# A change to a kernel

A Trainium2 kernel in Tile for eight cores. Each change is traced through the code before it is run; then its result is given, and at the end why.

## The reference

~~~python
import numpy as np
import jax
import jax.numpy as jnp
def _softmax(x, axis=-1):
    return jax.nn.softmax(x, axis=axis)
def _gelu(x):
    return jax.nn.gelu(x, approximate=True)
def _silu(x):
    return jax.nn.silu(x)
def _sigmoid(x):
    return jax.nn.sigmoid(x)
def _layernorm(x, axis=-1, eps=1e-5):
    m = jnp.mean(x, axis=axis, keepdims=True)
    v = jnp.var(x, axis=axis, keepdims=True)
    return (x - m) / jnp.sqrt(v + eps)
def _scatter_add(tgt, idx, src, axis=0):
    return tgt.at[idx].add(src)
def _segment_sum(src, seg, n):
    return jax.ops.segment_sum(src, seg, n)
kernel_name = 'mk_conv_preact_d2_conv_nhwc32_3b29c3'
def setup_float32(seed: int = 0):
    np.random.seed(seed)
    _w = jnp.asarray
    def _rec_inputs():
        import jax
        import jax.numpy as jnp
        _gk = jax.random.key(0)
        x = -7.109e-05 + 0.9999 * jax.random.normal(jax.random.fold_in(_gk, 1), (8, 512, 512, 32), jnp.float32)
        return x
    x = _rec_inputs()
    def _L0_conv_setup():
        import jax, jax.numpy as jnp
        import numpy as np
        B, H, Wd, C = (8, 512, 512, 32)
        MODES = 32
        key = jax.random.key(0)
        k1, k2 = jax.random.split(key)
        x = jax.random.normal(k1, (B, H, Wd, C), dtype=jnp.float32)
        scale = (2.0 / (C + C)) ** 0.5
        W = jax.random.normal(k2, (MODES, MODES, C, C), dtype=jnp.float32) * scale
        return {'x': x, 'W': W}
    _L0_conv_all = _L0_conv_setup()
    _L0_conv_in = {k: v for k, v in _L0_conv_all.items() if k in ('W', )}
    del _L0_conv_all
    def _L1_conv_setup():
        import jax, jax.numpy as jnp
        import numpy as np
        from jax import lax
        K = 5
        PAD = K - 1
        PAD_L = PAD // 2
        PAD_R = PAD - PAD_L
        def _mvcnn_down(inputs, w, b):
            kernel = jnp.transpose(w[:, :, 0, :], (1, 0, 2))
            def conv_row(x):
                return lax.conv_general_dilated(x, kernel, window_strides=(1,), padding=[(PAD_L, PAD_R)], dimension_numbers=('NWC', 'WIO', 'NWC'))
            rows = jnp.transpose(inputs, (1, 0, 2, 3))
            def step(carry, row):
                x = row + carry
                r = jax.nn.relu(conv_row(x) + b)
                return (r, r)
            init = jnp.zeros_like(rows[0])
            _, out_rows = lax.scan(step, init, rows)
            return jnp.transpose(out_rows, (1, 0, 2, 3))
        key = jax.random.key(0)
        k1, k2 = jax.random.split(key)
        B, H, W, C = (16, 256, 256, 32)
        inputs = jax.random.normal(k1, (B, H, W, C), dtype=jnp.float32)
        w = jax.random.normal(k2, (C, K, 1, C), dtype=jnp.float32) * 0.05
        b = jnp.zeros((C,), dtype=jnp.float32)
        return {'inputs': inputs, 'w': w, 'b': b}
    _L1_conv_all = _L1_conv_setup()
    _L1_conv_in = {k: v for k, v in _L1_conv_all.items() if k in ('w', 'b', )}
    del _L1_conv_all
    return {
        "x": x,
        "L0_conv_W": _L0_conv_in["W"],
        "L1_conv_w": _L1_conv_in["w"],
        "L1_conv_b": _L1_conv_in["b"],
    }
def reference_float32(x, L0_conv_W, L1_conv_w, L1_conv_b):
    import jax
    import jax.numpy as jnp
    def _L0_conv_ref(x, W):
        import jax, jax.numpy as jnp
        import numpy as np
        B, H, Wd, C = (8, 512, 512, 32)
        MODES = 32
        modes = W.shape[0]
        h, w = (x.shape[1], x.shape[2])
        xf = jnp.fft.rfft2(x, axes=(1, 2))
        low = xf[:, :modes, :modes, :]
        out_low = jnp.einsum('bxyc,xycd->bxyd', low, W.astype(xf.dtype))
        out_f = jnp.pad(out_low, ((0, 0), (0, xf.shape[1] - modes), (0, xf.shape[2] - modes), (0, 0)))
        return jnp.fft.irfft2(out_f, s=(h, w), axes=(1, 2))
    def _L1_conv_ref(inputs, w, b):
        import jax, jax.numpy as jnp
        import numpy as np
        from jax import lax
        K = 5
        PAD = K - 1
        PAD_L = PAD // 2
        PAD_R = PAD - PAD_L
        def _mvcnn_down(inputs, w, b):
            kernel = jnp.transpose(w[:, :, 0, :], (1, 0, 2))
            def conv_row(x):
                return lax.conv_general_dilated(x, kernel, window_strides=(1,), padding=[(PAD_L, PAD_R)], dimension_numbers=('NWC', 'WIO', 'NWC'))
            rows = jnp.transpose(inputs, (1, 0, 2, 3))
            def step(carry, row):
                x = row + carry
                r = jax.nn.relu(conv_row(x) + b)
                return (r, r)
            init = jnp.zeros_like(rows[0])
            _, out_rows = lax.scan(step, init, rows)
            return jnp.transpose(out_rows, (1, 0, 2, 3))
        return _mvcnn_down(inputs, w, b)
    def _gn(v, G=16, eps=1e-5):
        B_, H_, W_, C_ = v.shape
        g = v.reshape(B_, H_, W_, G, C_ // G)
        m = jnp.mean(g, axis=(1, 2, 4), keepdims=True)
        s = jnp.var(g, axis=(1, 2, 4), keepdims=True)
        return ((g - m) / jnp.sqrt(s + eps)).reshape(v.shape)
    def _ln_c(v, eps=1e-6):
        m = jnp.mean(v, axis=-1, keepdims=True)
        s = jnp.var(v, axis=-1, keepdims=True)
        return (v - m) / jnp.sqrt(s + eps)
    def _ln_t(v, eps=1e-5):
        m = jnp.mean(v, axis=-1, keepdims=True)
        s = jnp.var(v, axis=-1, keepdims=True)
        return (v - m) / jnp.sqrt(s + eps)
    def _to_tokens(v):
        B_, H_, W_, C_ = v.shape
        return v.reshape(B_, H_ * W_, C_)
    def _from_tokens(t, like):
        return t.reshape(like.shape)
    x = x + _L0_conv_ref(_gn(x), L0_conv_W)
    x = x + _L1_conv_ref(_gn(x), L1_conv_w, L1_conv_b)
    return x
_drawn_inputs = setup_float32
def setup_float32(seed=0):
    import zlib
    import numpy as np
    out = dict(_drawn_inputs(seed))
    spreads = {'L1_conv_b': (0.0, 0.1)}
    factors = {}
    for name, (base, spread) in spreads.items():
        noise = np.random.default_rng([zlib.crc32(name.encode()), seed]).standard_normal(out[name].shape)
        drawn = base * np.exp(spread * noise) if base else spread * noise
        out[name] = jnp.asarray(drawn.astype(out[name].dtype))
    for name, factor in factors.items():
        out[name] = (out[name] * factor).astype(out[name].dtype)
    return out
def setup_inputs():
    return {k: jnp.asarray(v).astype(jnp.bfloat16) for k, v in setup_float32(0).items()}
def reference(**inputs):
    out = reference_float32(**{k: v.astype(jnp.float32) for k, v in inputs.items()})
    return jax.tree.map(lambda v: v.astype(jnp.bfloat16), out)
~~~

## The kernel

This version passes the check below.

~~~python
import numpy as np
import ml_dtypes
from concourse import mybir
import concourse.bass as bass
from concourse.libnrt import logical_to_physical_core_id, get_dma_mask_from_physical
BF = mybir.dt.bfloat16
FP = mybir.dt.float32
ALU = mybir.AluOpType
ACTF = mybir.ActivationFunctionType
ET = mybir.EngineType
H = 512
N = 512 * 512
CR = 4
NCH = H // CR
RING = 4
SLOTS = 5
ND = 8
UR = 32
TB = 16
DEPTH = 2
EPS = 1e-5
def input_shard_spec():
    return {
        "x": (("core_a", "core_b", "hbm"), None, None, None),
        "L0_conv_W": (("core_a", "core_b", "hbm"), None, None, None),
    }
def _consts():
    b16 = ml_dtypes.bfloat16
    k = np.arange(32)
    t = np.arange(512)
    ang = 2 * np.pi * ((t[:, None] * k[None, :]) % 512) / 512.0
    cos, sin = np.cos(ang), np.sin(ang)
    F = np.stack([cos, -sin], -1).reshape(4, 128, 64).transpose(1, 0, 2)
    Gre = np.stack([cos, -sin], -1)
    Gim = np.stack([sin, cos], -1)
    G = np.stack([Gre, Gim], 1).reshape(4, 128, 2, 64).transpose(1, 0, 2, 3)
    a = np.where(k == 0, 1.0, 2.0) / N
    Rt = np.concatenate([(cos * a).T, (sin * a).T], 0)
    Rt = Rt.reshape(64, 64, 2, 4).transpose(2, 0, 1, 3).reshape(128, 256)
    E = np.stack([cos, -sin], -1).reshape(512, 64).T
    E2 = np.zeros((128, 2, 512))
    E2[:64, 0] = E
    E2[64:, 1] = E
    I = np.eye(128)
    c = np.arange(128) % 32
    D = (c[:, None] == c[None, :]).astype(float)
    A = (c[:, None] // 2 == c[None, :] // 2).astype(np.float32) / (2.0 * N)
    J = np.zeros((128, 64))
    J[2 * k + 1, 2 * k] = -1.0
    J[2 * k, 2 * k + 1] = 1.0
    cb = lambda v: np.ascontiguousarray(v.reshape(v.shape[0], -1)).astype(b16)
    return cb(I), cb(E2), np.concatenate([cb(F), cb(G), cb(D), cb(J)], 1), cb(Rt), A
def kernel(tc, ins, outs):
    nc = tc.nc
    x, W, cw, cbias = ins["x"], ins["L0_conv_W"], ins["L1_conv_w"], ins["L1_conv_b"]
    out = outs[0]
    PE, ACT, DVE, SP, g = nc.tensor, nc.scalar, nc.vector, nc.sync, nc.gpsimd
    ost = nc.alloc_sbuf_tensor("ost", [128, RING, 512], BF)
    rcv = [nc.alloc_sbuf_tensor(f"rcv{i}", [128, 7, 512], BF) for i in range(SLOTS)]
    ready = nc.alloc_semaphore("ready")
    sent = [nc.alloc_semaphore(f"sent{i}") for i in range(RING)]
    arrive = [nc.alloc_semaphore(f"arrive{i}") for i in range(SLOTS)]
    credit = [nc.alloc_semaphore(f"credit{i}") for i in range(SLOTS)]
    csent = nc.alloc_semaphore("csent")
    stored = nc.alloc_semaphore("stored")
    dsem = tc.alloc_semaphore("dsem", fresh=True)
    i_np, e2_np, big_np, rt_np, f32_np = _consts()
    i_d = nc.inline_tensor(i_np, "ci")
    e2_d = nc.inline_tensor(e2_np, "ce2")
    big_d = nc.inline_tensor(big_np, "cbig")
    rt_d = nc.inline_tensor(rt_np, "crt")
    f32_d = nc.inline_tensor(f32_np, "cf32")
    import contextlib
    with contextlib.ExitStack() as st:
        cpool = st.enter_context(tc.sbuf_pool(name="const", bufs=1))
        xpool = st.enter_context(tc.sbuf_pool(name="x", bufs=1))
        E2t = cpool.tile([128, 1024], BF, name="E2")
        E2 = E2t[:].rearrange("p (a b) -> p a b", a=2)
        I_t = cpool.tile([128, 128], BF, name="I")
        I = I_t[:]
        ones_t = cpool.tile([128, 128], BF, name="ones")
        ones = ones_t[:]
        W3 = cpool.tile([128, 3, 128], BF, name="W3")
        kapD = cpool.tile([128, 128], BF, name="kapD")
        bb = cpool.tile([128, 1], BF, name="bb")
        bf = cpool.tile([128, 1], FP, name="bf")
        sm = [cpool.tile([128, 8], FP, name=f"sm{i}") for i in range(4)]
        sct = cpool.tile([128, 24], FP, name="sct")
        sc = [sct[:, i:i + 1] for i in range(24)]
        S2 = cpool.tile([128, 128], BF, name="S2")
        hib = cpool.tile([128, 1], BF, name="hib")
        uL = [cpool.tile([128, 68 + TB], BF, name=f"uL{i}") for i in range(2)]
        uR = [cpool.tile([128, 68 + TB], BF, name=f"uR{i}") for i in range(2)]
        epool = st.enter_context(tc.sbuf_pool(name="early", bufs=1))
        xbt = [epool.tile([128, 4096], BF, name="xb0")]
        rrp = st.enter_context(tc.sbuf_pool(name="rr", bufs=2))
        ptmp = tc.sbuf_pool(name="tmpc", bufs=1)
        flat = lambda t: t.rearrange("p a b -> p (a b)")
        wmine = flat(rcv[4][:, 0:2])
        Wn = flat(rcv[4][:, 4:6])
        Ysb = flat(rcv[4][0:64, 2:4])
        XB = [flat(rcv[i][:, 2:4]).rearrange("p (a b c d) -> p a b c d", a=4, b=32, c=4) for i in (3, 1)]
        junk = rcv[3][:, 4]
        Yd = rcv[2][:, 4].rearrange("p (a b c) -> p a b c", a=8, b=32)
        Agg, diag, onesf = [rcv[2][:, i, 0:256].bitcast(FP) for i in range(3)]
        Z = flat(ost[:]).rearrange("p (r k c) -> p r k c", r=2, k=32)
        xt = {}
        xv = x[0].rearrange("(hc h) w c -> hc h (w c)", h=128)
        x0p = [xpool.tile([128, 8192], BF, name=f"x0p{i}") for i in range(2)]
        for wc in range(4):
            xt[0, wc] = x0p[wc // 2][:, (wc % 2) * 4096:(wc % 2) * 4096 + 4096]
            for hc in range(1, 4):
                xt[hc, wc] = xpool.tile([128, 4096], BF, name=f"x{hc}_{wc}")[:]
        def xblk(hc, q):
            return xt[hc, q // 32][:, (q % 32) * 128:(q % 32 + 1) * 128]
        tp_ = ptmp.__enter__()
        big = tp_.tile([128, 256], BF, name="big")[:]
        bg2 = flat(rcv[0][:, 0:2])[:, 0:big_np.shape[1] - 256]
        Rt = tp_.tile([128, 256], BF, name="Rt")
        F = big[:, 0:256].rearrange("p (a b) -> p a b", a=4)
        G = bg2[:, 0:512].rearrange("p (a r b) -> p a r b", a=4, r=2)
        DJ = rcv[0][:, 3, 0:192]
        D = DJ[:, 0:128]
        J = DJ[:, 128:192]
        wq = W3[:].rearrange("p a b -> p (a b)")[:, 0:160]
        M3 = rcv[0][:, 2, 0:384].rearrange("p (a b) -> p a b", a=3)
        short = [flat(rcv[3][:, 5:7]), flat(rcv[1][:, 0:2])]
        def load(wc, hc):
            SP.dma_start(out=xt[hc, wc], in_=xv[hc, :, wc * 4096:(wc + 1) * 4096])
        pW = tc.sbuf_pool(name="pW", bufs=1, side="right")
        pWp = pW.__enter__()
        Wsb = [pWp.tile([128, 8, 512], BF, name=f"Wsb{i}") for i in range(2)]
        pa = tc.sbuf_pool(name="pa", bufs=1)
        pap = pa.__enter__()
        SP.dma_start(out=big, in_=big_d[:, 0:256])
        def loads(wc):
            for hc in range(4):
                load(wc, hc)
            if wc == 0:
                SP.dma_start(out=bg2[:, 0:512], in_=big_d[:, 256:768])
                SP.dma_start(out=I, in_=i_d[:, :])
            if wc == 3:
                SP.dma_start(out=Agg, in_=f32_d[:, :])
                SP.dma_start(out=DJ, in_=big_d[:, 768:])
        loads(0)
        st.enter_context(tc.manual_schedule(engines={ET.Pool}))
        g.dma_start(out=Wn, in_=W[:, :, :, :].rearrange("k x c d -> (k x) (c d)"))
        for k in range(4):
            g.dma_start(out=wq[32 * k:32 * k + 32, :], in_=cw.rearrange("i k o c -> i (k o c)"))
            g.dma_start(out=bb[32 * k:32 * k + 32, :], in_=cbias.rearrange("(c o) -> c o", o=1))
        za = ACT.partition_id() >> 4
        zs = SP.partition_id() >> 4
        pid = SP.partition_id()
        st.enter_context(tc.manual_schedule(engines={ET.PE, ET.Activation, ET.DVE}))
        def grp(name, i):
            e = str(i.ins.engine)
            other = {"EngineType.Activation": "EngineType.DVE", "EngineType.DVE": "EngineType.Activation"}[e]
            tc.declare_no_dep(i.ins, group=name + other, reason="disjoint parts")
            tc.add_to_no_dep_group(name + e, i.ins)
        DVE.memset(ones, 1.0)
        for i in range(4):
            DVE.memset(sm[i][:], 0.0)
        for t in uL + uR:
            DVE.memset(t[:], 0.0)
        eps = sc[23]
        DVE.memset(eps, EPS)
        ACT.activation(sc[22], eps, ACTF.Sqrt)
        for i in (3, 1):
            DVE.memset(flat(rcv[i][:, 2:4]), 0.0)
        m3q = [lambda: DVE.memset(M3.rearrange("p a b -> p (a b)"), 0.0), lambda: DVE.tensor_copy(out=bf[:], in_=bb[:])]
        for sh in (-1, 0, 1):
            for ri in range(4):
                for ro in range(4):
                    k = 4 * sh + ri - ro + 2
                    if 0 <= k < 5:
                        m3q.append(lambda sh=sh, ri=ri, ro=ro, k=k: DVE.tensor_copy(out=M3[32 * ri:32 * ri + 32, sh + 1, 32 * ro:32 * ro + 32], in_=wq[32 * ri:32 * ri + 32, 32 * k:32 * k + 32]))
        psX = tc.psum_pool(name="psX", bufs=1)
        ppx = psX.__enter__()
        X = ppx.tile([128, 8, 64], FP, name="X")
        SS = ppx.tile([128, 2], FP, name="st")
        psA = tc.psum_pool(name="psA", bufs=1)
        pp = psA.__enter__()
        state = {"ss": True, "x": True}
        def ssmm(s):
            for j in range(8):
                PE.matmul(SS[:, 0:1], lhsT=s[:, j * 128:(j + 1) * 128], rhs=ones[:, 0:1], start=state["ss"], stop=True, skip_group_check=True)
                state["ss"] = False
        uw = pap.tile([128, 1024], BF, name="sq", bufs=4)[:, 0:512]
        DVE.memset(uw, 0.0)
        wt = pp.tile([128, 16, UR], FP, name="xtp")
        for i in range(10):
            PE.matmul(wt[:].rearrange("p a b -> p (a b)"), lhsT=ones, rhs=uw, start=True, stop=True, skip_group_check=True)
        def stage2(wc, Z, mid={}):
            PE.matmul(SS[0:32, 1:2], lhsT=Z[:, 0, 0, :], rhs=ones[:, 0:1], start=False, stop=True, skip_group_check=True)
            for gg in range(8):
                if gg in mid:
                    mid[gg]()
                for ri in range(2):
                    PE.matmul(X[:, gg, :], lhsT=Z[:, ri, 4 * gg:4 * gg + 4, :].rearrange("p a b -> p (a b)"), rhs=G[:, wc, ri, :],
                              start=state["x"], stop=True, skip_group_check=True)
                    state["x"] = False
        nvar1, s1, is1, Nm = sc[2:6]
        V1, m1 = sct[:, 0:2], sc[1]
        st1 = None
        def norm1_stats():
            nonlocal st1
            DVE.tensor_copy(out=sm[0][:, 0:1], in_=SS[:, 0:1])
            DVE.tensor_copy(out=sm[0][0:32, 1:2], in_=SS[0:32, 1:2])
            st1 = ppx.tile([128, 2], FP, name="st")
            PE.matmul(st1[:], lhsT=Agg[:], rhs=sm[0][:, 0:2], start=True, stop=True)
        xb0 = xbt[0][:].rearrange("p (r q) -> p r q", q=128)
        def xtr(bk):
            t = pp.tile([128, 16, UR], FP, name="xtp")
            for i in range(16):
                q = 16 * bk + i
                PE.matmul(t[:, i], lhsT=xblk(0, q), rhs=I[:, 0:UR], start=(i == 0), stop=True, skip_group_check=True)
            return t
        def xte(bk, t):
            ACT.copy(xb0[:, :, 16 * bk:16 * bk + 16].rearrange("p r q -> p q r"), t[:])
        xtsteps = {(1, 1): 0, (1, 2): 1, (1, 3): 2, (2, 1): 3, (2, 2): 4, (2, 3): 5, (3, 1): 6, (3, 2): 7}
        pendz, pends = None, None
        for wc in range(4):
            zt = [pp.tile([128, 8, 64], FP, name="z", bufs=5) for _ in range(4)]
            for hc in range(4):
                def zmm(c0):
                    for c in range(c0, c0 + 8):
                        PE.matmul(zt[c // 8][:, c % 8, :], lhsT=xt[hc, wc][:, c::32], rhs=F[:, hc, :], start=(hc == 0 and c % 8 == 0), stop=True, skip_group_check=True)
                last = wc == 3 and hc == 3
                def sq(qt):
                    s = pap.tile([128, 1024], BF, name="sq", bufs=4)[:] if qt < 2 else short[qt - 2]
                    src = xt[hc, wc][:, qt * 1024:(qt + 1) * 1024]
                    if qt == 1 or (qt == 3 and not last):
                        ACT.activation(s, src, ACTF.Square)
                    else:
                        DVE.tensor_tensor(out=s, in0=src, in1=src, op=ALU.mult)
                    return s
                def add(a, b):
                    DVE.tensor_tensor(out=a, in0=a, in1=b, op=ALU.add)
                if (wc, hc) in ((1, 3), (2, 1), (2, 2), (2, 3)):
                    for f in m3q[:6]:
                        f()
                    del m3q[:6]
                if wc == 0 and hc == 3:
                    DVE.transpose(out=wmine.rearrange("p (x d) -> p d x", d=32), in_=Wn.rearrange("p (c d) -> p d c", d=32))
                sqs = [sq(qt) for qt in range(4)]
                if not last:
                    add(sqs[0], sqs[2])
                    add(sqs[1], sqs[3])
                    if (wc, hc) != (3, 2):
                        g.tensor_tensor(out=sqs[0], in0=sqs[0], in1=sqs[1], op=ALU.add)
                    zmm(0)
                    zmm(8)
                    if hc == 0 and wc < 3:
                        loads(wc + 1)
                    zmm(16)
                    zmm(24)
                    if (wc, hc) in xtsteps:
                        bk = xtsteps[wc, hc]
                        xte(bk, xtr(bk))
                    if pends is not None:
                        ssmm(pends)
                    pends = sqs[0]
                    if (wc, hc) == (3, 2):
                        ssmm(sqs[0])
                        ssmm(sqs[1])
                else:
                    for c0 in range(0, 32, 8):
                        zmm(c0)
                if last:
                    def evac(b):
                        src = zt[b][:].rearrange("p c (k r) -> p r k c", r=2)
                        dst = Z[:, :, :, 8 * b:8 * b + 8]
                        if b != 2:
                            grp("Zw", ACT.copy(dst, src))
                        else:
                            grp("Zw", DVE.tensor_copy(out=dst, in_=src))
                    for b in range(4):
                        evac(b)
                    ACT.copy(Rt[0:1, 0:1], eps[0:1])
                    ACT.copy(E2t[0:1, 0:1], eps[0:1])
                    SP.dma_start(out=Rt[:], in_=rt_d[:, :])
                    SP.dma_start(out=E2t[:], in_=e2_d[:, :])
                    for s in sqs:
                        ssmm(s)
                    stage2(wc, Z, {4: norm1_stats})
                else:
                    if pendz is not None and hc == 0:
                        stage2(*pendz)
                        pendz = None
                    if hc == 3:
                        for b in range(4):
                            src = zt[b][:].rearrange("p c (k r) -> p r k c", r=2)
                            dst = Z[:, :, :, 8 * b:8 * b + 8]
                            if b % 2 == 0:
                                ACT.copy(dst, src)
                            else:
                                DVE.tensor_copy(out=dst, in_=src)
                        pendz = (wc, Z)
        with tc.collective(replica_groups=[list(range(8))], shared_outs=[t[:] for t in Wsb], sems=2) as cc:
            recv = cc.sems
            g.keepalive_nop([g.lower_ap(xt[3, 3])])
            for i in range(2):
                cc.remote_dma_broadcast_einops(Wsb[i][:], wmine[:, 512 * i:512 * i + 512], remote_sem=recv[i], repeat="R p f -> S p R f")
            for i in range(2):
                cc.wait_inc(recv[i], 16, acquire=[Wsb[i][:]])
        DVE.tensor_copy(out=V1, in_=st1[:])
        DVE.scalar_tensor_tensor(out=nvar1, in0=m1, scalar=m1, in1=V1[:, 0:1], op0=ALU.mult, op1=ALU.subtract)
        ACT.activation(is1, nvar1, ACTF.Sqrt, bias=eps, scale=-1.0)
        DVE.tensor_scalar(out=Nm, in0=m1, scalar1=float(N), scalar2=None, op0=ALU.mult)
        DVE.reciprocal(out=s1, in_=is1)
        psA.__exit__(None, None, None)
        psB = tc.psum_pool(name="psB", bufs=1)
        pp = psB.__enter__()
        def bank():
            return pp.tile([128, 512], FP, name="b", bufs=6)
        def warm(n):
            t = bank()
            for i in range(n):
                PE.matmul(t[:, 0:128], lhsT=ones, rhs=ones, start=True, stop=True, skip_group_check=True)
        warm(17)
        for hf in range(2):
            for j in range(4):
                q = slice(32 * j, 32 * j + 32)
                src = X[q, 4 * hf:4 * hf + 4].rearrange("p g (k r) -> p (g k) r", r=2)
                dst = XB[hf][q, :, :, j, :].rearrange("p g k r -> p (g k) r")
                if j % 2 == 0:
                    grp("XBw", DVE.tensor_scalar(out=dst, in0=src, scalar1=s1[q], scalar2=None, op0=ALU.mult))
                else:
                    grp("XBw", ACT.activation(dst, src, ACTF.Copy, scale=s1[q]))
            if hf == 0:
                i_ = DVE.tensor_scalar(out=XB[0][0:32, 0, 0, 0, 0:1], in0=X[0:32, 0, 0:1], scalar1=Nm[0:32], scalar2=s1[0:32], op0=ALU.subtract, op1=ALU.mult)
                tc.add_to_no_dep_group("XBwEngineType.DVE", i_.ins)
        pa.__exit__(None, None, None)
        pd = tc.sbuf_pool(name="pd", bufs=1)
        pdp = pd.__enter__()
        P = [pdp.tile([128, 8, 128], BF, name=f"P{i}") for i in range(4)]
        for t in P:
            g.memset(t[:].rearrange("p a b -> p (a b)"), 0.0)
        DVE.memset(onesf, 1.0)
        def extract(t, dst, b, eng, j, gn):
            q = slice(32 * j, 32 * j + 32)
            s = t[q].rearrange("p (g k f e) -> p g k f e", g=2, k=8, f=4)[:, :, :, j, :]
            d = dst[q, :, 16 * b:16 * b + 16].rearrange("p k (g e) -> p g k e", e=8)
            if eng == "A":
                grp(gn, ACT.copy(d, s))
            else:
                grp(gn, DVE.tensor_copy(out=d, in_=s))
        Ydf = Yd.rearrange("p k y r -> p k (y r)")
        Yx = [bank() for _ in range(4)]
        for hx in range(2):
            for hf in range(2):
                for b in range(2 * hx, 2 * hx + 2):
                    for i in range(2):
                        for kg in range(4 * hf, 4 * hf + 4):
                            gg = 2 * b + i
                            PE.matmul(Yx[b][:, i * 256 + kg * 32:i * 256 + kg * 32 + 32], lhsT=Wsb[hf][:, gg, (kg - 4 * hf) * 128:(kg - 4 * hf + 1) * 128],
                                      rhs=XB[hx][:, gg % 4, 4 * kg:4 * kg + 4].rearrange("p a b c -> p (a b c)"), start=True, stop=True, skip_group_check=True)
        for b in range(4):
            for j in range(4):
                extract(Yx[b], Ydf, b, "DADA"[j], j, "Ydw")
        pW.__exit__(None, None, None)
        pdT = tc.sbuf_pool(name="pT", bufs=1, side="right")
        pdTp = pdT.__enter__()
        T = pdTp.tile([128, 64, 128], BF, name="T")
        XDp = bank()
        for hf in range(2):
            xbv = XB[hf].rearrange("p g (k f) y r -> p k f g (y r)", f=4)
            for j in range(4):
                PE.matmul(XDp[32 * j:32 * j + 32, :].rearrange("p (k g e) -> p k g e", g=8, e=8)[:, :, 4 * hf:4 * hf + 4], lhsT=D[:, 32 * j:32 * j + 32],
                          rhs=xbv[:, :, j], start=True, stop=True, skip_group_check=True)
        Yp = [bank(), bank()]
        for kg in range(8):
            PE.matmul(Yp[kg // 4][0:64, 128 * (kg % 4):128 * (kg % 4) + 128], lhsT=Yd[:, kg].rearrange("p y r -> p (y r)"), rhs=I, start=True, stop=True, skip_group_check=True)
        Yf = Ysb
        grp("Yf", ACT.copy(Yf[:, 0:512], Yp[0][0:64]))
        y2 = Yd.rearrange("p k y r -> p (k y r)")
        xd2 = XDp[:]
        S = sm[1]
        DVE.scalar_tensor_tensor(out=S[0:32, 4:5], in0=y2[0:32, 0:1], scalar=0.5 / N, in1=y2[0:32, 0:1], op0=ALU.mult, op1=ALU.mult)
        DVE.scalar_tensor_tensor(out=S[0:32, 5:6], in0=y2[0:32, 1:2], scalar=-0.5 / N, in1=y2[0:32, 1:2], op0=ALU.mult, op1=ALU.mult)
        DVE.tensor_copy(out=S[0:32, 6:7], in_=y2[0:32, 0:1])
        grp("Yf", DVE.tensor_copy(out=Yf[:, 512:1024], in_=Yp[1][0:64]))
        DVE.scalar_tensor_tensor(out=junk, in0=y2, scalar=2.0 / N, in1=y2, op0=ALU.mult, op1=ALU.mult, accum_out=S[:, 2:3])
        DVE.scalar_tensor_tensor(out=junk[0:32, 0:64], in0=y2[0:32, 0:64], scalar=-1.5 / N, in1=y2[0:32, 0:64], op0=ALU.mult, op1=ALU.mult, accum_out=S[0:32, 3:4])
        DVE.scalar_tensor_tensor(out=junk, in0=xd2, scalar=4.0 / N, in1=y2, op0=ALU.mult, op1=ALU.mult, accum_out=S[:, 0:1])
        def hot(n):
            for i in range(n):
                PE.matmul(X[:].rearrange("p a b -> p (a b)"), lhsT=ones, rhs=E2t[:, 0:512], start=True, stop=True, skip_group_check=True)
        hot(2)
        def pstage(b):
            t = bank()
            for i in range(8):
                d = 8 * b + i
                for k in range(2):
                    PE.matmul(t[32 * k:32 * k + 32, 64 * i:64 * i + 64], lhsT=Yf[:, d::32], rhs=I[0:64, 0:64] if k % 2 == 0 else J[0:64, :],
                              start=True, stop=True, skip_group_check=True)
            ACT.copy(P[b][0:64, :, 0:64], t[0:64].rearrange("p (a b) -> p a b", b=64))
            (DVE if b < 2 else g).tensor_copy(out=P[b][64:128, :, 64:128], in_=P[b][0:64, :, 0:64])
        def tstage(b, eng):
            t = bank()
            for i in range(2):
                d = 2 * b + i
                PE.matmul(t[:, 256 * i:256 * i + 256], lhsT=P[d // 8][:, d % 8, :], rhs=Rt[:], start=True, stop=True, skip_group_check=True)
            dst = T[:].rearrange("p q (r d) -> p d (q r)", d=32)[:, 2 * b:2 * b + 2]
            src = t[:].rearrange("p (d e) -> p d e", d=2)
            if eng == "D":
                grp("Tw", DVE.tensor_copy(out=dst, in_=src))
            else:
                grp("Tw", ACT.copy(dst, src))
        def unit0(b, eng):
            t = bank()[:].rearrange("p (q r) -> p q r", r=UR)
            xs = xb0[:, :, 16 * b:16 * b + 16].rearrange("p r q -> p q r")
            if eng == "A":
                i_ = PE.matmul(t, lhsT=I, rhs=xs, start=True, stop=True, skip_group_check=True)
                for e in ("Activation", "DVE"):
                    tc.declare_no_dep(i_.ins, group="xbwEngineType." + e, reason="disjoint parts")
            for i in range(0, 16, 2):
                PE.matmul(t[:, i:i + 2], lhsT=T[:, 8 * b + i // 2, :], rhs=E2[:, :, 0:UR], start=(eng == "D" and i == 0), stop=True, skip_group_check=True)
            if eng == "A":
                grp("xbw", ACT.activation(xs, t, ACTF.Identity, bias=kap))
            else:
                grp("xbw", DVE.scalar_tensor_tensor(out=xs, in0=t, scalar=kap, in1=xs, op0=ALU.add, op1=ALU.add))
        V = sm[2]
        w1, w2, m2, var2, s2, is2, bs, nbs, kap = sc[6:15]
        X_ = mybir.AxisListType.X
        pstage(0)
        pstage(1)
        DVE.scalar_tensor_tensor(out=junk[0:32, 0:64], in0=xd2[0:32, 0:64], scalar=-2.0 / N, in1=y2[0:32, 0:64], op0=ALU.mult, op1=ALU.mult, accum_out=S[0:32, 1:2])
        hot(2)
        tstage(0, "A")
        tstage(1, "D")
        tstage(2, "A")
        tstage(3, "D")
        st2 = ppx.tile([128, 8], FP, name="st")
        PE.matmul(st2[:, 0:7], lhsT=Agg, rhs=S[:, 0:7], start=True, stop=True)
        pstage(2)
        tstage(4, "A")
        tstage(5, "D")
        DVE.tensor_reduce(out=V[:, 0:1], in_=st2[:, 0:2], axis=X_, op=ALU.add)
        DVE.tensor_reduce(out=V[:, 1:2], in_=st2[:, 2:6], axis=X_, op=ALU.add)
        DVE.tensor_copy(out=V[:, 2:3], in_=st2[:, 6:7])
        DVE.scalar_tensor_tensor(out=w1, in0=V[:, 0:1], scalar=is1, in1=nvar1, op0=ALU.mult, op1=ALU.subtract)
        DVE.scalar_tensor_tensor(out=w2, in0=V[:, 2:3], scalar=V[:, 2:3], in1=V[:, 1:2], op0=ALU.mult, op1=ALU.subtract)
        DVE.tensor_scalar(out=var2, in0=w1, scalar1=w2, scalar2=0.0, op0=ALU.subtract, op1=ALU.max)
        tstage(6, "A")
        pstage(3)
        tstage(7, "D")
        ACT.activation(is2, var2, ACTF.Sqrt, bias=eps)
        DVE.tensor_tensor(out=m2, in0=m1, in1=V[:, 2:3], op=ALU.add)
        tstage(8, "A")
        tstage(9, "D")
        g.tensor_scalar(out=diag, in0=I, scalar1=is2, scalar2=None, op0=ALU.mult)
        DVE.reciprocal(out=s2, in_=is2)
        g.tensor_tensor(out=bs, in0=bf[:], in1=is2, op=ALU.mult)
        g.tensor_tensor(out=kap, in0=bs, in1=m2, op=ALU.subtract)
        g.tensor_scalar(out=nbs, in0=bf[:], scalar1=is2, scalar2=-1.0, op0=ALU.mult, op1=ALU.mult)
        tstage(10, "A")
        tstage(11, "A")
        tstage(12, "D")
        tstage(13, "A")
        tstage(14, "D")
        tstage(15, "A")
        inv = ppx.tile([128, 128], FP, name="st")
        PE.matmul(inv[:], lhsT=onesf, rhs=diag, start=True, stop=True)
        vv = sm[3]
        DVE.tensor_scalar(out=hib[:], in0=kap, scalar1=-1.0, scalar2=None, op0=ALU.mult)
        DVE.tensor_copy(out=vv[0:32, 0:1], in_=hib[0:32])
        DVE.scalar_tensor_tensor(out=vv[32:64, 0:1], in0=kap[32:64], scalar=-1.0, in1=hib[32:64], op0=ALU.mult, op1=ALU.subtract)
        DVE.scalar_tensor_tensor(out=W3[:], in0=M3, scalar=s2, in1=inv[:].unsqueeze(1).to_broadcast([128, 3, 128]), op0=ALU.mult, op1=ALU.mult)
        g.tensor_scalar(out=kapD[:], in0=D, scalar1=vv[:, 0:1], scalar2=None, op0=ALU.mult)
        g.tensor_scalar(out=S2[:], in0=I, scalar1=s2, scalar2=None, op0=ALU.mult)
        for b in range(8):
            unit0(b, "DADDADAD"[b])
        xrow0 = xbt[0][:, 0:128]
        for t, q0, o in ((uL[0], 0, 1), (uR[0], 64 - TB, 2)):
            DVE.tensor_scalar(out=t[:, o:o + 64 + TB], in0=xrow0[:, q0:q0 + 64 + TB], scalar1=bs, scalar2=None, op0=ALU.subtract)
        def mask_for(s, d):
            m = get_dma_mask_from_physical(s, d)
            bits = [i for i in range(16) if m >> i & 1]
            k = (s * 4) % len(bits)
            return sum(1 << b for b in (bits + bits)[k:k + ND])
        with tc.tile_critical(name="comm", done={(dsem, 1): [ost[:]] + [t[:] for t in rcv]}) as section:
            g.sem_inc(dsem, 1)
            for arm in g.switch_core_id(n=128):
                rank = arm.logical % 8
                chip0 = arm.logical - rank
                def credit_out(slot):
                    for r in range(1, 8):
                        d = logical_to_physical_core_id(chip0 + r)
                        m = get_dma_mask_from_physical(arm.pa.phys, d)
                        g.remote_sem_update(remote_sem=credit[slot], local_sem=csent, pid=d % 8, routing_id=arm.pa.rid, dma_engine_mask=m & -m)
                if rank == 0:
                    for k in range(SLOTS):
                        credit_out(k)
                    for k in range(NCH - SLOTS):
                        g.wait_ge(stored, k + 1)
                        credit_out(k % SLOTS)
                    g.wait_ge(csent, NCH * 7)
                else:
                    d = logical_to_physical_core_id(chip0)
                    m = mask_for(arm.pa.phys, d)
                    for k in range(NCH):
                        g.wait_ge(ready, k + 1)
                        g.wait_ge(credit[k % SLOTS], k // SLOTS + 1)
                        g.remote_dma(rcv[k % SLOTS][:, rank - 1, :], ost[:, k % RING, :], remote_sem=arrive[k % SLOTS], local_sem=sent[k % RING],
                                     pid=d % 8, routing_id=arm.pa.rid, dma_engine_mask=m)
                    for i in range(RING):
                        g.wait_ge(sent[i], ((NCH - 1 - i) // RING + 1) * ND)
        rrs = {}
        prbank = None
        def xstore(row):
            if row < 128:
                return xbt[row // 32 % 2][:].rearrange("p (r q) -> p r q", q=128), row % 32
            return x0p[row // 64 % 2][:].rearrange("p (r q) -> p r q", q=128), row % 64
        def xchunk(k):
            t, r = xstore(4 * k)
            return t[:, r:r + 4].rearrange("p r q -> p (r q)")
        def xrow(h, q0, q1):
            t, r = xstore(h)
            return t[:, r, q0:q1]
        def produce(row0, nr):
            nw = 512 // nr
            hc, ho = row0 // 128, row0 % 128
            fs, evs = [], []
            for q0 in range(0, 128, nw):
                cell = {}
                def mm(kind, i, q0=q0, cell=cell):
                    def f():
                        if "t" not in cell:
                            cell["t"] = bank()[:].rearrange("p (w h) -> p w h", w=nw)
                        q = q0 + i
                        if kind == 0:
                            PE.matmul(cell["t"][:, i], lhsT=xblk(hc, q),
                                      rhs=I[:, ho:ho + nr], start=(i == 0), stop=True, skip_group_check=True)
                        else:
                            PE.matmul(cell["t"][:, i:i + 2], lhsT=T[:, q // 2, :], rhs=E2[:, :, row0:row0 + nr], start=False, stop=True, skip_group_check=True)
                    return f
                def ev(q0=q0, cell=cell):
                    t, r = xstore(row0)
                    ACT.activation(t[:, r:r + nr, q0:q0 + nw].rearrange("p r q -> p q r"), cell["t"], ACTF.Identity, bias=kap)
                fs += [mm(0, i) for i in range(nw)] + [mm(1, i) for i in range(0, nw, 2)]
                evs.append((min(len(fs) + 4, 128 // nw * (nw + nw // 2)), ev))
            for i, (pos, ev) in reversed(list(enumerate(evs))):
                fs.insert(pos, ev)
            return fs
        obs = {}
        def out_early(k):
            fs = []
            def kap_mm(a):
                if a == 0:
                    obs[k] = psC.tile([128, 4, 128], FP, name="ob", bufs=2)
                PE.matmul(obs[k][:, a], lhsT=ones, rhs=kapD[:], start=(a == 0), stop=True, skip_group_check=True)
            def x_mm(a):
                PE.matmul(obs[k][:, a], lhsT=xchunk(k)[:, a::4], rhs=I, start=False, stop=True, skip_group_check=True)
            for a in range(4):
                fs += [lambda a=a: kap_mm(a), lambda a=a: x_mm(a)]
            return fs
        def out_late(k):
            def r_mm(a):
                PE.matmul(obs[k][:, a], lhsT=rrs[k][:, a::4], rhs=S2[:], start=False, stop=True, skip_group_check=True)
            def ev():
                if k >= RING:
                    ACT.wait_ge(sent[k % RING], za + (k // RING) * ND)
                i_ = ACT.copy(ost[:, k % RING, :], obs[k][:].rearrange("p a b -> p (a b)"))
                tc.declare_no_dep(i_.ins, section, reason="slot semaphores order the ring")
                tc.add_to_no_dep_group("ostw", i_.ins)
                n_ = ACT.keepalive_nop([ACT.lower_ap(ost[:, k % RING, :])])
                tc.declare_no_dep(n_.ins, section, reason="slot semaphores order the ring")
                ACT.sem_inc(ready, 1)
            return [lambda a=a: r_mm(a) for a in range(4)] + [ev]
        units = [(r, 32) for r in range(32, 128, 32)] + [(r, 64) for r in range(128, 512, 64)]
        span = [(0, 28), (34, 60), (66, 88), (90, 125)] + [(r + (2 if r > 128 else 0), r + 60) for r in range(128, 448, 64)]
        psB.__exit__(None, None, None)
        psX.__exit__(None, None, None)
        psC = st.enter_context(tc.psum_pool(name="psC", bufs=1))
        bank = lambda: psC.tile([128, 512], FP, name="pr", bufs=2)
        pd.__exit__(None, None, None)
        ptmp.__exit__(None, None, None)
        xbt.append(st.enter_context(tc.sbuf_pool(name="xb", bufs=1)).tile([128, 4096], BF, name="xb1"))
        work, earlyq, lateq, ui = [], [], [], 0
        wend = 0
        def pace(q, slots):
            m = -(-len(q) // max(1, slots))
            for f in q[:m]:
                f()
            del q[:m]
        def fill(part, h):
            hh = h % CR
            if lateq and h <= 2 * CR + 1:
                if hh == 1:
                    pace(lateq, 1)
            elif lateq and h <= 10 * CR + 1:
                if 2 * hh + part >= 3:
                    pace(lateq, 1)
            elif lateq and 2 * hh + part >= 3:
                pace(lateq, 2 * (2 - hh) + 2 - part)
            if earlyq:
                pace(earlyq, 2 * (3 - hh) + 2 - part)
            if work:
                pace(work, 2 * (wend - h) + 2 - part)
        for h in range(H):
            j, k, hh = h % TB, h // CR, h % CR
            n = 2 * (-(-(63 + TB - j) // 2))
            cu, nx = h % 2, (h + 1) % 2
            e = 64 + TB
            if hh == 0:
                earlyq += out_early(k)
                psL = psC.tile([128, CR, 72 + TB], FP, name="psL", bufs=2)
                psR = psC.tile([128, CR, 72 + TB], FP, name="psR", bufs=2)
            if ui < len(units) and span[ui][0] == h:
                assert not work
                work, wend = produce(*units[ui]), span[ui][1]
                ui += 1
            def step(dst, src, w0, w1):
                DVE.scalar_tensor_tensor(out=dst, in0=src, scalar=nbs, in1=xrow(h + 1, w0, w1), op0=ALU.max, op1=ALU.add)
            for s in range(3):
                PE.matmul(psL[:, hh, 8:8 + n], lhsT=W3[:, s], rhs=uL[cu][:, s:s + n], start=(s == 0), stop=(s == 2), skip_group_check=True)
            if h + 1 < H:
                step(uL[nx][:, 1:1 + n], psL[:, hh, 8:8 + n], 0, n)
            def relu(half, src):
                c0 = TB if half else 8
                ACT.activation(rrs[k][:].rearrange("p (h q) -> p h q", h=4)[:, :, 64 * half:64 * half + 64], src[:, :, c0:c0 + 64], ACTF.Relu, bias=bs)
            if hh == CR - 1:
                rrs[k] = rrp.tile([128, 512], BF, name="rr")
                if k == 0:
                    relu(0, psL)
            fill(0, h)
            for s in range(3):
                PE.matmul(psR[:, hh, e - n:e], lhsT=W3[:, s], rhs=uR[cu][:, e + 1 - n + s:e + 1 + s], start=(s == 0), stop=(s == 2), skip_group_check=True)
            if h + 1 < H:
                if j == TB - 1:
                    step(uL[nx][:, 65:65 + TB], psR[:, hh, TB:2 * TB], 64, 64 + TB)
                    step(uR[nx][:, 2:2 + TB], psL[:, hh, 72 - TB:72], 64 - TB, 64)
                step(uR[nx][:, e + 2 - n:e + 2], psR[:, hh, e - n:e], 128 - n, 128)
            if hh == CR - 1:
                if k > 0:
                    relu(0, psL)
                relu(1, psR)
            fill(1, h)
            if hh == CR - 1:
                assert not lateq and not earlyq
                lateq += out_late(k)
        for f in lateq:
            f()
        for case in tc.Switch({ET.SP: pid != 0}, 2):
            if case == 0:
                with tc.manual_schedule(engines={ET.SP}):
                    dmas = {}
                    def fin(k):
                        n = SP.keepalive_nop([SP.lower_ap(rcv[k % SLOTS][:])])
                        for d in dmas[k]:
                            tc.add_manual_dep(n.ins, d.ins.name, mybir.DependencyInfo(mybir.DependencyClass.Sync, mybir.DependencyReason.DATA), reason="stored")
                        SP.sem_inc(stored, 1)
                        SP.sem_inc(sent[k % RING], ND)
                    def own(k):
                        SP.wait_ge(ready, zs + (k + 1))
                        d = SP.dma_start(out=out[0, k * CR:k * CR + CR].flatten().rearrange("(p f) -> p f", p=128), in_=ost[:, k % RING, :])
                        tc.declare_no_dep(d.ins, group="ostw", reason="slot semaphores order the ring")
                        dmas[k] = [d]
                    own(0)
                    for k in range(NCH):
                        if k + 1 < NCH:
                            own(k + 1)
                        SP.wait_ge(arrive[k % SLOTS], zs + (k // SLOTS + 1) * ND * 7)
                        dmas[k].append(SP.dma_start(out=out[1:8, k * CR:k * CR + CR].rearrange("b h w c -> b (h w c)").rearrange("b (p f) -> p b f", p=128), in_=rcv[k % SLOTS][:]))
                        if k >= DEPTH:
                            fin(k - DEPTH)
                    for k in range(NCH - DEPTH, NCH):
                        fin(k)
        pdT.__exit__(None, None, None)
~~~

## The check

Each version is built for the chip and then run in the instruction-level simulator with its race detector on. The run must end, and the outputs must be finite and agree with the reference within bounds. A version can fail by a data race, a semaphore race, a deadlock, NaN or inf, wrong values, a read of memory that it has not written, or a refusal by the build. The simulator fills memory that was never written with NaN and refuses most reads of bytes that still belong to an earlier tile. Tile gives a tile its slot at its first write; tiles of one tag take their slots in the order in which the code first writes them, while other ready work may be reordered; a deadlock over slots is found when the kernel is built.

## Change 1, to the kernel above

~~~diff
--- before.py
+++ after.py
@@ -509,7 +509,7 @@
         rrs = {}
         prbank = None
         def xstore(row):
-            if row < 128:
+            if row < 192:
                 return xbt[row // 32 % 2][:].rearrange("p (r q) -> p r q", q=128), row % 32
             return x0p[row // 64 % 2][:].rearrange("p (r q) -> p r q", q=128), row % 64
         def xchunk(k):
@@ -568,8 +568,8 @@
                 tc.declare_no_dep(n_.ins, section, reason="slot semaphores order the ring")
                 ACT.sem_inc(ready, 1)
             return [lambda a=a: r_mm(a) for a in range(4)] + [ev]
-        units = [(r, 32) for r in range(32, 128, 32)] + [(r, 64) for r in range(128, 512, 64)]
-        span = [(0, 28), (34, 60), (66, 88), (90, 125)] + [(r + (2 if r > 128 else 0), r + 60) for r in range(128, 448, 64)]
+        units = [(r, 32) for r in range(32, 192, 32)] + [(r, 64) for r in range(192, 512, 64)]
+        span = [(0, 28), (34, 60), (66, 97), (100, 124), (132, 150), (151, 189)] + [(r + 2, r + 60) for r in range(192, 448, 64)]
         psB.__exit__(None, None, None)
         psX.__exit__(None, None, None)
         psC = st.enter_context(tc.psum_pool(name="psC", bufs=1))
@@ -665,6 +665,4 @@
                         dmas[k].append(SP.dma_start(out=out[1:8, k * CR:k * CR + CR].rearrange("b h w c -> b (h w c)").rearrange("b (p f) -> p b f", p=128), in_=rcv[k % SLOTS][:]))
                         if k >= DEPTH:
                             fin(k - DEPTH)
-                    for k in range(NCH - DEPTH, NCH):
-                        fin(k)
         pdT.__exit__(None, None, None)
~~~

### Trace

1. The hunks in order.
   - `xstore` moves its boundary from row 128 to 192, so rows 128..191 live in `xbt[0]`/`xbt[1]` instead of `x0p[0]`.
   - `units` and `span` become five 32-row units (32, 64, 96, 128, 160) and five 64-row units (192..448), with new pacing windows.
   - The tail loop `for k in range(NCH - DEPTH, NCH): fin(k)` on SP goes. It touches `stored`, `sent[2]`, `sent[3]` and the waits on the last output DMAs.

2. Counts. `units` has 5 + 5 = 10 entries. `span` has 6 literals plus `range(192, 448, 64)`, which gives 4, so also 10. The pairing is 32:(0,28), 64:(34,60), 96:(66,97), 128:(100,124), 160:(132,150), 192:(151,189), 256:(194,252), 320:(258,316), 384:(322,380), 448:(386,444). `assert not work` holds: `pace(work, 2 * (wend - h) + 2 - part)` has one slot at h = wend, part 1, which empties the list, and every start exceeds the previous end (150 then 151 is the tightest).

3. Operands of the moved units. Row 128: hc = 1, ho = 0, `I[:, 0:32]`. Row 160: `I[:, 32:64]`. Row 192: nr = 64, nw = 8, `I[:, 64:128]`, `E2[:, :, 192:256]`. Each bank takes 512 fp32. All in range.

4. Are old rows overwritten too early?
   - Unit 128 writes `xbt[0]` over rows 64..95, last used at h = 95 (`out_early(23)` empties by then); it starts at 100.
   - Unit 160 writes `xbt[1]` over rows 96..127, last used at 127; it starts at 132.
   - Unit 192 writes `x0p[1]`, whose source columns `xblk(0, q>=64)` were last read by unit 96, finished at 97; it starts at 151.
   - Unit 256 writes `x0p[0]` at 194, also after that source is dead. Unit 320 overwrites rows 192..255 from 258.

   Closed by the start values.

5. Are new rows ready before use? The first reader of row r is `step(...)` at h = r-1, through `xrow(h + 1, w0, w1)`. Deadlines are 31, 63, 95, 127, 159, 191, 255, 319, 383, 447. The ends are 28, 60, **97**, 124, 150, 189, 252, 316, 380, 444. Only unit 96 ends past its deadline.

6. Does early pacing save unit 96? With nr = 32, nw = 16 there are 8 groups of 16 + 8 matmuls plus 8 evacuations: 200 closures. At h = 66, part 0 there are 2*31 + 2 = 64 slots. ceil(200/64) = 4 is taken for eight calls, leaving 168 over 56 slots, then exactly 3 per call. Before `fill(0, 95)` six slots remain, so 18 closures are left. Evacuation 6 goes in at matmul position 172 and evacuation 7 at 192, so the last 18 closures are 17 matmuls and evacuation 7. Columns q = 112..127 are therefore unwritten in program order.

7. At h = 95, j = 15 and n = 64. The left step reads columns 0..63, already written. `fill(0, 95)` runs three more closures. Then `step(uR[nx]..., 128 - n, 128)` reads row 96, columns 64..127, of which 112..127 still precede their writer. Evacuation 7 comes out only in `fill(1, 97)`: 18, 15, 12, 9, 6, 3 closures remain before successive calls. The right steps at h = 96 and 97 consequently also take rows 97 and 98 stale.

8. What do those bytes hold? `xstore(96)` is `xbt[1]`, local row 0, last written by unit 32 for row 32. It is the same tile `xb1`, written and finite, so neither NaN nor a refused read follows. Tile orders the DVE read before the later ACT write as a write-after-read. That ordering avoids a race and keeps the stale value.

9. Does the output also see it? `earlyq += out_early(24)` at h = 96 paces 8 closures over 8 calls, and `earlyq` runs before `work` in `fill`. `x_mm(0)` comes at h = 96, part 1 and `x_mm(1)` at h = 97, part 1, both before evacuation 7. Each takes all four rows of chunk 24 through `xchunk(k)[:, a::4]`, including the late columns for its residue, so the residual term itself comes from rows 32..35. The difference is between independent samples of roughly unit spread, in every core's image, and the recurrence carries its part downward as well.

10. Removed tail. `fin` now covers k = 0..125. Pool waits on `stored` up to NCH-SLOTS = 123, met. ACT at k = 127 needs `sent[3]` >= 31*8, supplied by k = 3..123, 31 calls; k = 126 needs `sent[2]` through k = 122. Rank 0's Pool ends on `csent`, not on `sent`. No wait is starved. The last four stores lose their explicit completion wait; Tile's kernel-tail drain is described, but its code for these DMAs is not printed, so that point stays undecided.

11. Weighing. The moved storage and the removed tail show no hang. The window end 97 against deadline 95 is certain on every schedule, since program order itself puts the reads before the write. Forecast: the run ends with finite but wrong values from row 96 on, in w columns 448..511 first.

Verdict before the run: it gives wrong values (chance of passing: 4 in 100).

### Result

The version gave wrong values.

~~~text
AssertionError: relative error 3.110989e-02 > 2e-2
assert 0.031109894165196515 < 0.02
~~~

## Trying a fix

Steps 6 to 9 found it: window (66, 97) leaves evacuation 7 behind the row-96 steps at h = 95 and `x_mm(0)`, `x_mm(1)` of chunk 24. The 32 of 65536 row-column blocks that those two take stale give about sqrt(2 * 32 / 65536) = 0.031, against the measured 0.03111.

~~~diff
--- before.py
+++ after.py
@@ -570,5 +570,5 @@
             return [lambda a=a: r_mm(a) for a in range(4)] + [ev]
         units = [(r, 32) for r in range(32, 192, 32)] + [(r, 64) for r in range(192, 512, 64)]
-        span = [(0, 28), (34, 60), (66, 97), (100, 124), (132, 150), (151, 189)] + [(r + 2, r + 60) for r in range(192, 448, 64)]
+        span = [(0, 28), (34, 60), (66, 94), (100, 124), (132, 150), (151, 189)] + [(r + 2, r + 60) for r in range(192, 448, 64)]
         psB.__exit__(None, None, None)
         psX.__exit__(None, None, None)
~~~

With end 94 the 200 closures have 58 slots, and `fill(1, 94)` empties `work` before either step of h = 95. The start stays 66, after the last use of rows 32..63. The other nine windows already meet their deadlines, and the next starts at 100. No space or tile is added. The removed `fin` tail remains the open risk, but the failed run reached the comparison of values with it removed. Chance of passing: 93 in 100.

The patched version passed the check.

The run confirms that ending the window at 94 cures the fault on the simulator; the patched version was not run on a chip. It gives up three iterations of the widened window and keeps the moved storage and the removed `fin` loop. The pass does not confirm the try's 0.031: it takes the error for an RMS ratio of independent unit-spread values, a guess, since the metric is not printed. The code shows no other window to mend.

## Why change 1 failed

The rule comes from the code: each evacuation in `work` must come before the first read of the columns that it writes. Evacuation 7 of the unit of row 96 writes columns 112..127. The left `step` at h = 95 does not read them, but the right `step` does, between `fill(0, 95)` and `fill(1, 95)`. `pace` keeps the last closure for part 1 of the end iteration, so an end of 95 is still too late and 94 is the latest that works. The kernel before the change ended this unit at 88. A chip would be harmed too, since program order itself put the reads before the write; not run.

The trace in hindsight. Steps 5 to 7 decided it, and their counts hold: the end against the deadline, 18 closures left before `fill(0, 95)`, and evacuation 7 in `fill(1, 97)`. Step 9 found what, by an estimate over an unprinted metric, is most of the error.

Step 10 left the removed `fin` tail undecided because it rested on Tile code that is not printed. The patched version lacks that loop too and the simulator accepts it; whether a chip would is not run. The same pass supports steps 3 and 4, since the moved storage stays as it was.

To carry over. When a paced work queue gets a new window, compare its end with the first iteration that reads the rows it produces, and count which closures are still queued at that point. A reused buffer holding finite old rows then gives wrong values without any race report.
